# A change to a kernel

A Trainium2 kernel in Tile for eight cores. Each change is traced through the code before it is run; then its result is given, and at the end why.

## The reference

~~~python
import numpy as np
import jax
import jax.numpy as jnp
def _softmax(x, axis=-1):
    return jax.nn.softmax(x, axis=axis)
def _gelu(x):
    return jax.nn.gelu(x, approximate=True)
def _silu(x):
    return jax.nn.silu(x)
def _sigmoid(x):
    return jax.nn.sigmoid(x)
def _layernorm(x, axis=-1, eps=1e-05):
    m = jnp.mean(x, axis=axis, keepdims=True)
    v = jnp.var(x, axis=axis, keepdims=True)
    return (x - m) / jnp.sqrt(v + eps)
def _scatter_add(tgt, idx, src, axis=0):
    return tgt.at[idx].add(src)
def _segment_sum(src, seg, n):
    return jax.ops.segment_sum(src, seg, n)
kernel_name = 'mk_adj_resnorm_d2_adj_r2_97d3ad'
def setup_float32(seed: int=0):
    np.random.seed(seed)
    _w = jnp.asarray
    def _rec_inputs():
        import jax
        import jax.numpy as jnp
        _gk = jax.random.key(0)
        x = -0.001003 + 1 * jax.random.normal(jax.random.fold_in(_gk, 1), (4096, 128), jnp.float32)
        _a = jax.random.bernoulli(jax.random.fold_in(_gk, 2), 0.000976562, (4096, 4096))
        _a = jnp.logical_or(_a, jnp.swapaxes(_a, -1, -2))
        _a = jnp.logical_or(_a, jnp.eye(4096, dtype=bool))
        _af = _a.astype(jnp.float32)
        _af = _af * jax.random.uniform(jax.random.fold_in(_gk, 3), (4096, 4096), jnp.float32, 0.05, 0.999999)
        adj = _af
        return (x, adj)
    x, adj = _rec_inputs()
    def _L0_gnn_setup():
        import jax, jax.numpy as jnp
        import numpy as np
        N = 3072
        HID = 128
        T = 350
        DENSITY = 0.05
        key = jax.random.key(0)
        k1, k2, k3, k4, k5, k6 = jax.random.split(key, 6)
        h = jax.random.normal(k1, (N, HID), dtype=jnp.float32)
        a = jax.random.uniform(k2, (N, N), dtype=jnp.float32)
        mask = jax.random.uniform(k3, (N, N)) < DENSITY
        adj = jnp.where(mask, a, 0.0)
        simlar = jax.random.normal(k4, (N, N), dtype=jnp.float32)
        s = 1.0 / np.sqrt(HID)
        W_proj = jax.random.uniform(k5, (HID, HID), minval=-s, maxval=s, dtype=jnp.float32)
        b_proj = jnp.zeros((HID,), dtype=jnp.float32)
        W_gcn = jax.random.uniform(k6, (HID, HID), minval=-s, maxval=s, dtype=jnp.float32)
        b_gcn = jnp.zeros((HID,), dtype=jnp.float32)
        return {'h': h, 'adj': adj, 'simlar': simlar, 'W_proj': W_proj, 'b_proj': b_proj, 'W_gcn': W_gcn, 'b_gcn': b_gcn}
    _L0_gnn_all = _L0_gnn_setup()
    _L0_gnn_in = {k: v for k, v in _L0_gnn_all.items() if k in ('W_proj', 'b_proj', 'W_gcn', 'b_gcn')}
    del _L0_gnn_all
    def _L1_gnn_setup():
        import jax, jax.numpy as jnp
        import numpy as np
        N = 4096
        IN_F = 128
        OUT_F = 128
        key = jax.random.key(0)
        ks = jax.random.split(key, 7)
        feats = jax.random.normal(ks[0], (N, IN_F), dtype=jnp.float32)
        node_adj = jax.random.normal(ks[1], (N, N), dtype=jnp.float32)
        edge_adj = jax.random.normal(ks[2], (N, N), dtype=jnp.float32)
        node_weight = jax.random.normal(ks[3], (2 * IN_F, OUT_F), dtype=jnp.float32) * 0.05
        node_bias = jax.random.normal(ks[4], (OUT_F,), dtype=jnp.float32) * 0.05
        edge_weight = jax.random.normal(ks[5], (IN_F, OUT_F), dtype=jnp.float32) * 0.05
        edge_bias = jax.random.normal(ks[6], (OUT_F,), dtype=jnp.float32) * 0.05
        return {'feats': feats, 'node_adj': node_adj, 'edge_adj': edge_adj, 'node_weight': node_weight, 'node_bias': node_bias, 'edge_weight': edge_weight, 'edge_bias': edge_bias}
    _L1_gnn_all = _L1_gnn_setup()
    _L1_gnn_in = {k: v for k, v in _L1_gnn_all.items() if k in ('node_weight', 'node_bias', 'edge_weight', 'edge_bias')}
    del _L1_gnn_all
    return {'x': x, 'adj': adj, 'L0_gnn_W_proj': _L0_gnn_in['W_proj'], 'L0_gnn_b_proj': _L0_gnn_in['b_proj'], 'L0_gnn_W_gcn': _L0_gnn_in['W_gcn'], 'L0_gnn_b_gcn': _L0_gnn_in['b_gcn'], 'L1_gnn_node_weight': _L1_gnn_in['node_weight'], 'L1_gnn_node_bias': _L1_gnn_in['node_bias'], 'L1_gnn_edge_weight': _L1_gnn_in['edge_weight'], 'L1_gnn_edge_bias': _L1_gnn_in['edge_bias']}
def reference_float32(x, adj, L0_gnn_W_proj, L0_gnn_b_proj, L0_gnn_W_gcn, L0_gnn_b_gcn, L1_gnn_node_weight, L1_gnn_node_bias, L1_gnn_edge_weight, L1_gnn_edge_bias):
    import jax
    import jax.numpy as jnp
    def _L0_gnn_ref(h, adj, simlar, W_proj, b_proj, W_gcn, b_gcn):
        import jax, jax.numpy as jnp
        import numpy as np
        N = 3072
        HID = 128
        T = 350
        DENSITY = 0.05
        sim = jnp.tanh(adj * simlar)
        filt = sim * (adj > 0).astype(sim.dtype)
        vals, idx = jax.lax.top_k(filt, T)
        nnz = jnp.sum(filt != 0, axis=1)
        keep = jnp.arange(T)[None, :] < nnz[:, None]
        rows = jnp.arange(filt.shape[0])[:, None]
        new_adj = jnp.zeros_like(filt).at[rows, idx].set(jnp.where(keep, vals, 0.0))
        h2 = jnp.tanh(h @ W_proj + b_proj)
        feat = jax.nn.relu(new_adj @ (h2 @ W_gcn) + b_gcn)
        return feat
    def _L1_gnn_ref(feats, node_adj, edge_adj, node_weight, node_bias, edge_weight, edge_bias):
        import jax, jax.numpy as jnp
        import numpy as np
        N = 4096
        IN_F = 128
        OUT_F = 128
        pos = jnp.matmul((node_adj > 0).astype(feats.dtype), feats)
        neg = jnp.matmul((node_adj < 0).astype(feats.dtype), feats)
        node_support = jnp.concatenate([pos, neg], axis=1)
        node_output = jnp.matmul(node_support, node_weight)
        node_output = node_output + node_bias * jnp.diagonal(edge_adj)[:, None]
        edge_support = jnp.matmul(edge_adj, feats)
        edge_output = jnp.matmul(edge_support, edge_weight)
        edge_output = edge_output + edge_bias * jnp.diagonal(node_adj)[:, None]
        return node_output + edge_output
    x = _layernorm(x + _L0_gnn_ref(x, adj, adj, L0_gnn_W_proj, L0_gnn_b_proj, L0_gnn_W_gcn, L0_gnn_b_gcn), axis=-1)
    x = _layernorm(x + _L1_gnn_ref(x, adj, adj, L1_gnn_node_weight, L1_gnn_node_bias, L1_gnn_edge_weight, L1_gnn_edge_bias), axis=-1)
    return x
_drawn_inputs = setup_float32
def setup_float32(seed=0):
    import zlib
    import numpy as np
    out = dict(_drawn_inputs(seed))
    spreads = {'L0_gnn_b_proj': (0.0, 0.1), 'L0_gnn_b_gcn': (0.0, 0.1)}
    factors = {'L1_gnn_node_bias': 4.151, 'L1_gnn_edge_bias': 3.981}
    for name, (base, spread) in spreads.items():
        noise = np.random.default_rng([zlib.crc32(name.encode()), seed]).standard_normal(out[name].shape)
        drawn = base * np.exp(spread * noise) if base else spread * noise
        out[name] = jnp.asarray(drawn.astype(out[name].dtype))
    for name, factor in factors.items():
        out[name] = (out[name] * factor).astype(out[name].dtype)
    return out
def setup_inputs():
    return {k: jnp.asarray(v).astype(jnp.bfloat16) for k, v in setup_float32(0).items()}
def reference(**inputs):
    out = reference_float32(**{k: v.astype(jnp.float32) for k, v in inputs.items()})
    return jax.tree.map(lambda v: v.astype(jnp.bfloat16), out)
~~~

## The kernel

This version passes the check below.

~~~python
import concourse.bass as bass
from concourse import mybir
from concourse.masks import make_identity
BF = mybir.dt.bfloat16
F32 = mybir.dt.float32
ALU = mybir.AluOpType
ACTF = mybir.ActivationFunctionType
ENG = mybir.EngineType
GROUPS = [list(range(8))]
EPS = 1e-5
def input_shard_spec():
    return {
        "adj": (("core_a", "core_b", "hbm"), None),
        "x": (("core_a", "core_b", "hbm"), None),
    }
def kernel(tc, ins, outs):
    nc = tc.nc
    adj, x, out = ins["adj"], ins["x"], outs[0]
    with (
        tc.sbuf_pool(name="big", bufs=1) as big,
        tc.sbuf_pool(name="const", bufs=1) as const,
        tc.sbuf_pool(name="work", bufs=2) as work,
        tc.psum_pool(name="pw", bufs=2) as pw,
    ):
        row = lambda v: v.rearrange("(a o) -> a o", a=1)
        at = [big.tile([128, 32, 256], BF, name=f"at{h}") for h in range(2)]
        pm = [big.tile([128, 32, 256], BF, name=f"pm{h}") for h in range(2)]
        nm = [big.tile([128, 32, 256], BF, name=f"nm{h}") for h in range(2)]
        nat = big.tile([128, 4096], BF, name="nat")
        xT = const.tile([128, 512], BF, name="xT")
        h2T = const.tile([128, 512], BF, name="h2T")
        Gm = const.tile([128, 4, 128], BF, name="Gm")
        G = big.tile([128, 8, 4, 128], BF, name="G")
        S = [big.tile([128, 32, 128], BF, name=f"S{q}") for q in range(4)]
        wp = const.tile([128, 128], BF, name="wp")
        wg = const.tile([128, 128], BF, name="wg")
        bp = const.tile([128, 1], BF, name="bp")
        wr = const.tile([128, 3, 128], BF, name="wr")
        wl = const.tile([128, 3, 128], BF, name="wl")
        wd = const.tile([128, 3, 128], BF, name="wd")
        bg = const.tile([128, 128], BF, name="bg")
        bne = const.tile([128, 128], BF, name="bne")
        diag = const.tile([128, 512], BF, name="diag")
        ones = const.tile([128, 128], BF, name="ones")
        ident = const.tile([128, 128], BF, name="ident")
        sel = const.tile([128, 2, 2, 128], BF, name="sel")
        xo = const.tile([128, 4, 128], BF, name="xo")
        mhalf = const.tile([128, 4], F32, name="mhalf")
        epst = const.tile([128, 1], F32, name="epst")
        warm = const.tile([128, 1], F32, name="warm")
        x1 = [const.tile([128, 2, 128], BF, name=f"x1{h}") for h in range(2)]
        xp = [const.tile([128, 2, 128], BF, name=f"xp{h}") for h in range(2)]
        every = [const.tile([128, 8, 2, 128], BF, name=f"every{h}") for h in range(2)]
        def load_t(q):
            nc.sync.dma_start_transpose(
                out=at[q // 2][:, :, (q % 2) * 128:(q % 2 + 1) * 128],
                in_=adj[q * 128:(q + 1) * 128, :])
        make_identity(nc, ident[:])
        nc.vector.memset(epst[:], EPS)
        nc.scalar.activation(warm[:], epst[:], ACTF.Tanh)
        nc.sync.dma_start(out=xo[:], in_=x[:, :].rearrange("(t p) f -> p t f", p=128))
        nc.scalar.dma_start(out=wp[:], in_=ins["L0_gnn_W_proj"][:, :])
        nc.scalar.dma_start(out=wg[:], in_=ins["L0_gnn_W_gcn"][:, :])
        nc.gpsimd.dma_start(out=bp[:], in_=ins["L0_gnn_b_proj"].rearrange("(p a) -> p a", a=1))
        load_t(0)
        nc.vector.memset(ones[:], 1.0)
        nc.vector.memset(bg[:], 0.0)
        nc.vector.memset(mhalf[:], -0.5)
        for h in range(2):
            nc.vector.memset(xp[h][:], 1.0)
        nc.gpsimd.dma_start(out=bg[0:1, :], in_=row(ins["L0_gnn_b_gcn"]))
        for g in range(4):
            nc.sync.dma_start(out=nat[:, g * 1024:(g + 1) * 1024], in_=adj[128:256, g * 1024:(g + 1) * 1024])
        def ln_a(src):
            st = work.tile([128, 6], F32, name="st")
            mv = work.tile([128, 2], F32, name="mv")
            ve = work.tile([128, 1], F32, name="ve")
            rs = work.tile([128, 1], F32, name="rs")
            nc.vector.bn_stats(st[:], src)
            nc.vector.bn_aggr(mv[:], st[:])
            nc.vector.tensor_scalar(ve[:], mv[:, 1:2], EPS, None, ALU.add)
            nc.gpsimd.tensor_tensor(rs[:], ve[:], mhalf[:, 0:1], ALU.pow)
            return mv, rs
        def u_piece(q, g):
            h, o = q // 2, (q % 2) * 128
            src = at[h][:, g * 8:g * 8 + 8, o:o + 128]
            r = work.tile([128, 8, 128], BF, name="r", bufs=2)
            u = work.tile([128, 8, 128], BF, name="u", bufs=4)
            nc.vector.tensor_scalar(r[:], src, 0.0, None, ALU.max)
            nc.vector.tensor_tensor(u[:], r[:], src, ALU.mult)
            nc.scalar.activation(S[q][:, g * 8:g * 8 + 8, :], u[:], ACTF.Tanh)
        def l0_mm(q):
            ps = pw.tile([128, 512], F32, name="ps")
            nc.tensor.matmul(ps[:, :128], ones[:], bg[:], start=True, stop=False)
            for k in range(32):
                nc.tensor.matmul(ps[:, :128], S[q][:, k, :], G[:, k // 4, k % 4, :], start=False, stop=(k == 31))
            return ps
        def l0_ln_a(q, ps):
            y = work.tile([128, 128], F32, name="y")
            nc.vector.scalar_tensor_tensor(y[:], ps[:, :128], 0.0, xo[:, q, :], ALU.max, ALU.add)
            mv, rs = ln_a(y[:])
            return q, y, mv, rs
        def l0_ln_b(a):
            q, y, mv, rs = a
            nc.vector.tensor_scalar(xp[q // 2][:, q % 2, 0:127], y[:, 0:127], mv[:, 0:1], rs[:], ALU.subtract, ALU.mult)
            return lambda: nc.vector.tensor_scalar(x1[q // 2][:, q % 2, :], y[:], mv[:, 0:1], rs[:], ALU.subtract, ALU.mult)
        def mask(m, h, e):
            dst, op = ((None, None), (pm, ALU.is_gt), (nm, ALU.is_lt))[m]
            v = lambda a: a[:].rearrange("p (r e t) i -> p e r (t i)", e=2, t=2)[:, e]
            nc.vector.tensor_scalar(v(dst[h]), v(at[h]), 0.0, None, op)
        def exchange(dst, src, pat):
            with tc.collective(replica_groups=GROUPS, shared_outs=[dst], sems=1) as cc:
                n = cc.remote_dma_broadcast_einops(dst, src, remote_sem=cc.sems[0], repeat=pat)
                cc.wait_inc(cc.sems[0], n, acquire=[dst])
        with tc.manual_schedule(engines={ENG.PE, ENG.DVE, ENG.Activation}):
            with tc.psum_pool(name="pe", bufs=2) as pe:
                tp = pe.tile([128, 8, 128], BF, name="tp", bufs=3)
                for t in range(4):
                    nc.tensor.transpose(tp[:, t, :], xo[:, t, :], ident[:])
                nc.vector.tensor_copy(xT[:], tp[:, 0:4, :].rearrange("p a b -> p (a b)"))
                ps = pe.tile([128, 512], F32, name="hps")
                nc.tensor.matmul(ps[:], wp[:], xT[:], start=True, stop=True)
                nc.scalar.activation(h2T[:], ps[:], ACTF.Tanh, bias=bp[:])
                ps = pe.tile([128, 512], F32, name="hps")
                for t in range(4):
                    nc.tensor.matmul(ps[:, t * 128:(t + 1) * 128], h2T[:, t * 128:(t + 1) * 128], wg[:], start=True, stop=True)
                nc.vector.tensor_copy(Gm[:].rearrange("p a b -> p (a b)"), ps[:])
                exchange(G[:], Gm[:], "R p t o -> S p R t o")
                load_t(2)
                load_t(3)
                for g in range(4):
                    u_piece(0, g)
                tps = []
                for g in range(4):
                    tp = pe.tile([128, 8, 128], BF, name="tp", bufs=3)
                    for k in range(8):
                        kk = g * 8 + k
                        nc.tensor.transpose(tp[:, k, :], nat[:, kk * 128:(kk + 1) * 128], ident[:])
                    nc.vector.tensor_copy(at[0][:, g * 8:(g + 1) * 8, 128:256], tp[:])
                    if g < 3:
                        u_piece(1, g)
            with tc.psum_pool(name="pacc", bufs=1, reuse_waits="tile") as pacc:
                acc = [[pacc.tile([128, 256], F32, name=f"acc{m}{h}") for h in range(2)] for m in range(3)]
                mats = [at, pm, nm]
                def l1_mm(e, m, h):
                    for r in range(8):
                        for t in range(2):
                            k = r * 4 + e * 2 + t
                            nc.tensor.matmul(acc[m][h][:], every[e][:, r, t, :], mats[m][h][:, k, :],
                                             start=(e == 0 and r == 0 and t == 0), stop=(e == 1 and r == 7 and t == 1))
                ps0 = l0_mm(0)
                u_piece(1, 3)
                ps1 = l0_mm(1)
                ln = l0_ln_a(0, ps0)
                u_piece(2, 0)
                fin0 = l0_ln_b(ln)
                u_piece(2, 1)
                ln = l0_ln_a(1, ps1)
                u_piece(2, 2)
                fin1 = l0_ln_b(ln)
                exchange(every[0][:], xp[0][:], "R p t f -> S p R t f")
                fin0()
                fin1()
                pid = nc.gpsimd.partition_id()
                nc.vector.memset(bne[:], 0.0)
                nc.vector.memset(diag[:], 0.0)
                nc.vector.memset(sel[:], 0.0)
                nw, ew = ins["L1_gnn_node_weight"], ins["L1_gnn_edge_weight"]
                nc.sync.dma_start(out=wr[:, 0, :], in_=ew[:, :])
                nc.sync.dma_start(out=wr[:, 1:3, :], in_=nw.rearrange("(s p) o -> p s o", s=2))
                nc.sync.dma_start(out=wl[:, 0, :], in_=ew[127:128, :].partition_broadcast(128))
                for s in range(2):
                    nc.sync.dma_start(out=wl[:, 1 + s, :], in_=nw[s * 128 + 127:s * 128 + 128, :].partition_broadcast(128))
                nc.sync.dma_start(out=bne[0:1, :], in_=row(ins["L1_gnn_node_bias"]))
                nc.sync.dma_start(out=bne[1:2, :], in_=row(ins["L1_gnn_edge_bias"]))
                flat = adj[:, :].flatten()
                body = flat[bass.ds(pid * 512, 511 * 4097)].rearrange("(a b) -> a b", b=4097)[:, 0:1].rearrange("a b -> b a")
                last = flat[bass.ds(pid * 512 + 511 * 4097, 1)].rearrange("(a b) -> a b", b=1)
                with nc.allow_non_contiguous_dma(reason="diagonal"):
                    for r in range(2):
                        nc.gpsimd.dma_start(out=diag[r:r + 1, 0:511], in_=body)
                        nc.gpsimd.dma_start(out=diag[r:r + 1, 511:512], in_=last)
                u_piece(2, 3)
                ps2 = l0_mm(2)
                u_piece(3, 0)
                u_piece(3, 1)
                ln = l0_ln_a(2, ps2)
                u_piece(3, 2)
                fin2 = l0_ln_b(ln)
                u_piece(3, 3)
                l1_mm(0, 0, 0)
                l1_mm(0, 0, 1)
                mask(1, 0, 0)
                mask(1, 1, 0)
                ps3 = l0_mm(3)
                ln = l0_ln_a(3, ps3)
                mask(2, 0, 0)
                fin3 = l0_ln_b(ln)
                exchange(every[1][:], xp[1][:], "R p t f -> S p R t f")
                mask(2, 1, 0)
                fin2()
                fin3()
                for m in (1, 2):
                    for h in range(2):
                        l1_mm(0, m, h)
                mask(1, 0, 1)
                mask(1, 1, 1)
                mask(2, 0, 1)
                mask(2, 1, 1)
                for s in range(2):
                    for t in range(2):
                        nc.vector.tensor_copy(sel[:, s, t, s * 64:(s + 1) * 64], ident[:].rearrange("p (c u) -> p u c", u=2)[:, t, :])
                nc.vector.tensor_tensor(wd[:], wr[:], wl[:], ALU.subtract)
                allf = [const.tile([128, 8, 2, 128], BF, name=f"allf{h}") for h in range(2)]
                nc.scalar.activation(warm[:], epst[:], ACTF.Sqrt)
                for h in range(2):
                    l1_mm(1, 1, h)
                for h in range(2):
                    ops = []
                    for t in range(2):
                        ps = pw.tile([128, 512], F32, name="ps")
                        ops.append(ps)
                        i0 = h * 256
                        nc.tensor.matmul(ps[:, :128], diag[:, i0:i0 + 256].rearrange("p (c u) -> p u c", u=2)[:, t, :], bne[:], start=True, stop=False)
                        for s in range(2):
                            nc.tensor.matmul(ps[:, :128], sel[:, s, t, :], x1[h][:, s, :], start=False, stop=False)
                    accs = work.tile([128, 3, 256], BF, name="accs")
                    nc.scalar.copy(accs[:, 1, :], acc[1][h][:])
                    l1_mm(1, 0, h)
                    nc.vector.tensor_copy(accs[:, 0, :], acc[0][h][:])
                    l1_mm(1, 2, h)
                    nc.vector.tensor_copy(accs[:, 2, :], acc[2][h][:])
                    fin = work.tile([128, 2, 128], BF, name="fin")
                    st = work.tile([128, 2, 6], F32, name="st2")
                    mv = work.tile([128, 2, 2], F32, name="mv2")
                    rs = work.tile([128, 2], F32, name="rs2")
                    for t in range(2):
                        for m in (1, 0, 2):
                            nc.tensor.matmul(ops[t][:, :128], accs[:, m, :].rearrange("p (c u) -> p u c", u=2)[:, t, :], wd[:, m, :], start=False, stop=(m == 2))
                        nc.vector.bn_stats(st[:, t, :], ops[t][:, :128])
                        nc.vector.bn_aggr(mv[:, t, :], st[:, t, :])
                    nc.scalar.activation(rs[:], mv[:, :, 1], ACTF.Sqrt, bias=epst[:])
                    nc.vector.reciprocal(rs[:], rs[:])
                    for t in range(2):
                        nc.vector.tensor_scalar(fin[:, t, :], ops[t][:, :128], mv[:, t, 0:1], rs[:, t:t + 1], ALU.subtract, ALU.mult)
                    exchange(allf[h][:], fin[:], "R p t f -> S p R t f")
                    nc.sync.dma_start(
                        out=out[:, :].rearrange("(r h p t) f -> h p r (t f)", r=8, h=2, t=2)[h],
                        in_=allf[h][:].rearrange("p r t f -> p r (t f)"))
~~~

## The check

Each version is built for the chip and then run in the instruction-level simulator with its race detector on. The run must end, and the outputs must be finite and agree with the reference within bounds. A version can fail by a data race, a semaphore race, a deadlock, NaN or inf, wrong values, a read of memory that it has not written, or a refusal by the build. The simulator fills memory that was never written with NaN and refuses most reads of bytes that still belong to an earlier tile. Tile gives a tile its slot at its first write; tiles of one tag take their slots in the order in which the code first writes them, while other ready work may be reordered; a deadlock over slots is found when the kernel is built.

## Change 1, to the kernel above

~~~diff
--- before.py
+++ after.py
@@ -26,12 +26,13 @@
         at = [big.tile([128, 32, 256], BF, name=f"at{h}") for h in range(2)]
         pm = [big.tile([128, 32, 256], BF, name=f"pm{h}") for h in range(2)]
         nm = [big.tile([128, 32, 256], BF, name=f"nm{h}") for h in range(2)]
-        nat = big.tile([128, 4096], BF, name="nat")
+        nats = {0: big.tile([128, 4096], BF, name="nat0"), 1: big.tile([128, 4096], BF, name="nat1")}
+        nats[3] = nats[0]
         xT = const.tile([128, 512], BF, name="xT")
         h2T = const.tile([128, 512], BF, name="h2T")
         Gm = const.tile([128, 4, 128], BF, name="Gm")
         G = big.tile([128, 8, 4, 128], BF, name="G")
-        S = [big.tile([128, 32, 128], BF, name=f"S{q}") for q in range(4)]
+        S = [big.tile([128, 32, 128], BF, name=f"S{q}") for q in range(2)] * 2
         wp = const.tile([128, 128], BF, name="wp")
         wg = const.tile([128, 128], BF, name="wg")
         bp = const.tile([128, 1], BF, name="bp")
@@ -55,22 +56,17 @@
             nc.sync.dma_start_transpose(
                 out=at[q // 2][:, :, (q % 2) * 128:(q % 2 + 1) * 128],
                 in_=adj[q * 128:(q + 1) * 128, :])
-        make_identity(nc, ident[:])
-        nc.vector.memset(epst[:], EPS)
-        nc.scalar.activation(warm[:], epst[:], ACTF.Tanh)
+        def load_n(q, g):
+            nc.sync.dma_start(out=nats[q][:, g * 1024:(g + 1) * 1024], in_=adj[q * 128:(q + 1) * 128, g * 1024:(g + 1) * 1024])
         nc.sync.dma_start(out=xo[:], in_=x[:, :].rearrange("(t p) f -> p t f", p=128))
         nc.scalar.dma_start(out=wp[:], in_=ins["L0_gnn_W_proj"][:, :])
-        nc.scalar.dma_start(out=wg[:], in_=ins["L0_gnn_W_gcn"][:, :])
+        nc.sync.dma_start(out=wg[:], in_=ins["L0_gnn_W_gcn"][:, :])
         nc.gpsimd.dma_start(out=bp[:], in_=ins["L0_gnn_b_proj"].rearrange("(p a) -> p a", a=1))
-        load_t(0)
-        nc.vector.memset(ones[:], 1.0)
-        nc.vector.memset(bg[:], 0.0)
-        nc.vector.memset(mhalf[:], -0.5)
-        for h in range(2):
-            nc.vector.memset(xp[h][:], 1.0)
-        nc.gpsimd.dma_start(out=bg[0:1, :], in_=row(ins["L0_gnn_b_gcn"]))
+        make_identity(nc, ident[:])
         for g in range(4):
-            nc.sync.dma_start(out=nat[:, g * 1024:(g + 1) * 1024], in_=adj[128:256, g * 1024:(g + 1) * 1024])
+            load_n(0, g)
+        for g in range(2):
+            load_n(1, g)
         def ln_a(src):
             st = work.tile([128, 6], F32, name="st")
             mv = work.tile([128, 2], F32, name="mv")
@@ -112,35 +108,14 @@
             with tc.collective(replica_groups=GROUPS, shared_outs=[dst], sems=1) as cc:
                 n = cc.remote_dma_broadcast_einops(dst, src, remote_sem=cc.sems[0], repeat=pat)
                 cc.wait_inc(cc.sems[0], n, acquire=[dst])
+        def evac(eng, dst, src):
+            if eng is nc.scalar:
+                nc.scalar.copy(dst, src)
+            else:
+                nc.vector.tensor_copy(dst, src)
         with tc.manual_schedule(engines={ENG.PE, ENG.DVE, ENG.Activation}):
-            with tc.psum_pool(name="pe", bufs=2) as pe:
-                tp = pe.tile([128, 8, 128], BF, name="tp", bufs=3)
-                for t in range(4):
-                    nc.tensor.transpose(tp[:, t, :], xo[:, t, :], ident[:])
-                nc.vector.tensor_copy(xT[:], tp[:, 0:4, :].rearrange("p a b -> p (a b)"))
-                ps = pe.tile([128, 512], F32, name="hps")
-                nc.tensor.matmul(ps[:], wp[:], xT[:], start=True, stop=True)
-                nc.scalar.activation(h2T[:], ps[:], ACTF.Tanh, bias=bp[:])
-                ps = pe.tile([128, 512], F32, name="hps")
-                for t in range(4):
-                    nc.tensor.matmul(ps[:, t * 128:(t + 1) * 128], h2T[:, t * 128:(t + 1) * 128], wg[:], start=True, stop=True)
-                nc.vector.tensor_copy(Gm[:].rearrange("p a b -> p (a b)"), ps[:])
-                exchange(G[:], Gm[:], "R p t o -> S p R t o")
-                load_t(2)
-                load_t(3)
-                for g in range(4):
-                    u_piece(0, g)
-                tps = []
-                for g in range(4):
-                    tp = pe.tile([128, 8, 128], BF, name="tp", bufs=3)
-                    for k in range(8):
-                        kk = g * 8 + k
-                        nc.tensor.transpose(tp[:, k, :], nat[:, kk * 128:(kk + 1) * 128], ident[:])
-                    nc.vector.tensor_copy(at[0][:, g * 8:(g + 1) * 8, 128:256], tp[:])
-                    if g < 3:
-                        u_piece(1, g)
-            with tc.psum_pool(name="pacc", bufs=1, reuse_waits="tile") as pacc:
-                acc = [[pacc.tile([128, 256], F32, name=f"acc{m}{h}") for h in range(2)] for m in range(3)]
+            with tc.psum_pool(name="pa", bufs=1, reuse_waits="tile") as pa:
+                acc = [[pa.tile([128, 256], F32, name=f"acc0{h}") for h in range(2)]]
                 mats = [at, pm, nm]
                 def l1_mm(e, m, h):
                     for r in range(8):
@@ -148,102 +123,169 @@
                             k = r * 4 + e * 2 + t
                             nc.tensor.matmul(acc[m][h][:], every[e][:, r, t, :], mats[m][h][:, k, :],
                                              start=(e == 0 and r == 0 and t == 0), stop=(e == 1 and r == 7 and t == 1))
-                ps0 = l0_mm(0)
-                u_piece(1, 3)
-                ps1 = l0_mm(1)
-                ln = l0_ln_a(0, ps0)
-                u_piece(2, 0)
-                fin0 = l0_ln_b(ln)
-                u_piece(2, 1)
-                ln = l0_ln_a(1, ps1)
-                u_piece(2, 2)
-                fin1 = l0_ln_b(ln)
-                exchange(every[0][:], xp[0][:], "R p t f -> S p R t f")
-                fin0()
-                fin1()
-                pid = nc.gpsimd.partition_id()
+                def ev_piece(eng, q, g, tp):
+                    o = (q % 2) * 128
+                    evac(eng, at[q // 2][:, g * 8:(g + 1) * 8, o:o + 128], tp[:])
+                nc.vector.memset(epst[:], EPS)
+                nc.scalar.activation(warm[:], epst[:], ACTF.Tanh)
+                nc.vector.memset(ones[:], 1.0)
+                nc.vector.memset(bg[:], 0.0)
+                nc.vector.memset(mhalf[:], -0.5)
+                for h in range(2):
+                    nc.vector.memset(xp[h][:], 1.0)
                 nc.vector.memset(bne[:], 0.0)
                 nc.vector.memset(diag[:], 0.0)
                 nc.vector.memset(sel[:], 0.0)
-                nw, ew = ins["L1_gnn_node_weight"], ins["L1_gnn_edge_weight"]
-                nc.sync.dma_start(out=wr[:, 0, :], in_=ew[:, :])
-                nc.sync.dma_start(out=wr[:, 1:3, :], in_=nw.rearrange("(s p) o -> p s o", s=2))
-                nc.sync.dma_start(out=wl[:, 0, :], in_=ew[127:128, :].partition_broadcast(128))
-                for s in range(2):
-                    nc.sync.dma_start(out=wl[:, 1 + s, :], in_=nw[s * 128 + 127:s * 128 + 128, :].partition_broadcast(128))
-                nc.sync.dma_start(out=bne[0:1, :], in_=row(ins["L1_gnn_node_bias"]))
-                nc.sync.dma_start(out=bne[1:2, :], in_=row(ins["L1_gnn_edge_bias"]))
-                flat = adj[:, :].flatten()
-                body = flat[bass.ds(pid * 512, 511 * 4097)].rearrange("(a b) -> a b", b=4097)[:, 0:1].rearrange("a b -> b a")
-                last = flat[bass.ds(pid * 512 + 511 * 4097, 1)].rearrange("(a b) -> a b", b=1)
-                with nc.allow_non_contiguous_dma(reason="diagonal"):
-                    for r in range(2):
-                        nc.gpsimd.dma_start(out=diag[r:r + 1, 0:511], in_=body)
-                        nc.gpsimd.dma_start(out=diag[r:r + 1, 511:512], in_=last)
-                u_piece(2, 3)
-                ps2 = l0_mm(2)
-                u_piece(3, 0)
-                u_piece(3, 1)
-                ln = l0_ln_a(2, ps2)
-                u_piece(3, 2)
-                fin2 = l0_ln_b(ln)
-                u_piece(3, 3)
-                l1_mm(0, 0, 0)
-                l1_mm(0, 0, 1)
-                mask(1, 0, 0)
-                mask(1, 1, 0)
-                ps3 = l0_mm(3)
-                ln = l0_ln_a(3, ps3)
-                mask(2, 0, 0)
-                fin3 = l0_ln_b(ln)
-                exchange(every[1][:], xp[1][:], "R p t f -> S p R t f")
-                mask(2, 1, 0)
-                fin2()
-                fin3()
-                for m in (1, 2):
+                nc.gpsimd.dma_start(out=bg[0:1, :], in_=row(ins["L0_gnn_b_gcn"]))
+                with tc.psum_pool(name="pe", bufs=1, reuse_waits="tile") as pe:
+                    def tr(q, g):
+                        tp = pe.tile([128, 8, 128], BF, name="tp", bufs=3)
+                        for k in range(8):
+                            kk = g * 8 + k
+                            nc.tensor.transpose(tp[:, k, :], nats[q][:, kk * 128:(kk + 1) * 128], ident[:])
+                        return tp
+                    tp = pe.tile([128, 8, 128], BF, name="tp", bufs=3)
+                    for t in range(4):
+                        nc.tensor.transpose(tp[:, t, :], xo[:, t, :], ident[:])
+                    nc.vector.tensor_copy(xT[:], tp[:, 0:4, :].rearrange("p a b -> p (a b)"))
+                    ps = pe.tile([128, 512], F32, name="hps")
+                    nc.tensor.matmul(ps[:], wp[:], xT[:], start=True, stop=True)
+                    nc.scalar.activation(h2T[:], ps[:], ACTF.Tanh, bias=bp[:])
+                    tps = {}
+                    tps[0, 0] = tr(0, 0)
+                    ev_piece(nc.vector, 0, 0, tps[0, 0])
+                    ps = pe.tile([128, 512], F32, name="hps")
+                    for t in range(4):
+                        nc.tensor.matmul(ps[:, t * 128:(t + 1) * 128], h2T[:, t * 128:(t + 1) * 128], wg[:], start=True, stop=True)
+                    nc.vector.tensor_copy(Gm[:].rearrange("p a b -> p (a b)"), ps[:])
+                    nc.vector.memset(nats[1][:, 2048:2049], 0.0)
+                    exchange(G[:], Gm[:], "R p t o -> S p R t o")
+                    for g in (2, 3):
+                        load_n(1, g)
+                    load_t(2)
+                    for g in range(4):
+                        load_n(3, g)
+                    for g in range(1, 4):
+                        tps[0, g] = tr(0, g)
+                    ev_piece(nc.scalar, 0, 1, tps[0, 1])
+                    u_piece(0, 0)
+                    ev_piece(nc.vector, 0, 2, tps[0, 2])
+                    u_piece(0, 1)
+                    ev_piece(nc.scalar, 0, 3, tps[0, 3])
+                    u_piece(0, 2)
+                    tps[1, 0] = tr(1, 0)
+                    ev_piece(nc.vector, 1, 0, tps[1, 0])
+                    u_piece(0, 3)
+                    tps[1, 1] = tr(1, 1)
+                    ev_piece(nc.scalar, 1, 1, tps[1, 1])
+                    u_piece(1, 0)
+                    ps0 = l0_mm(0)
+                    tps[1, 2] = tr(1, 2)
+                    ev_piece(nc.vector, 1, 2, tps[1, 2])
+                    u_piece(1, 1)
+                    tps[1, 3] = tr(1, 3)
+                    ev_piece(nc.scalar, 1, 3, tps[1, 3])
+                    u_piece(1, 2)
+                    ln0 = l0_ln_a(0, ps0)
+                    u_piece(1, 3)
+                    ps1 = l0_mm(1)
+                    u_piece(2, 0)
+                    fin0 = l0_ln_b(ln0)
+                    ln1 = l0_ln_a(1, ps1)
+                    u_piece(2, 1)
+                    fin1 = l0_ln_b(ln1)
+                    exchange(every[0][:], xp[0][:], "R p t f -> S p R t f")
+                    u_piece(2, 2)
+                    for g in range(4):
+                        tps[3, g] = tr(3, g)
+                        ev_piece((nc.vector, nc.scalar)[g % 2], 3, g, tps[3, g])
+                        if g == 1:
+                            u_piece(2, 3)
+                            l1_mm(0, 0, 0)
+                    fin0()
+                    fin1()
+                with tc.psum_pool(name="pb", bufs=1, reuse_waits="tile") as pb:
+                    for m in (1, 2):
+                        acc.append([pb.tile([128, 256], F32, name=f"acc{m}{h}") for h in range(2)])
+                    u_piece(3, 0)
+                    ps2 = l0_mm(2)
+                    u_piece(3, 1)
+                    mask(1, 0, 0)
+                    ln2 = l0_ln_a(2, ps2)
+                    u_piece(3, 2)
+                    fin2 = l0_ln_b(ln2)
+                    u_piece(3, 3)
+                    l1_mm(0, 0, 1)
+                    mask(1, 1, 0)
+                    l1_mm(0, 1, 0)
+                    ps3 = l0_mm(3)
+                    mask(2, 0, 0)
+                    ln3 = l0_ln_a(3, ps3)
+                    mask(2, 1, 0)
+                    fin3 = l0_ln_b(ln3)
+                    exchange(every[1][:], xp[1][:], "R p t f -> S p R t f")
+                    fin2()
+                    fin3()
+                    l1_mm(0, 1, 1)
+                    l1_mm(0, 2, 0)
+                    l1_mm(0, 2, 1)
+                    mask(1, 0, 1)
+                    mask(1, 1, 1)
+                    mask(2, 0, 1)
+                    mask(2, 1, 1)
+                    pid = nc.gpsimd.partition_id()
+                    nw, ew = ins["L1_gnn_node_weight"], ins["L1_gnn_edge_weight"]
+                    nc.scalar.dma_start(out=wr[:, 0, :], in_=ew[:, :])
+                    nc.scalar.dma_start(out=wr[:, 1:3, :], in_=nw.rearrange("(s p) o -> p s o", s=2))
+                    nc.scalar.dma_start(out=wl[:, 0, :], in_=ew[127:128, :].partition_broadcast(128))
+                    for s in range(2):
+                        nc.scalar.dma_start(out=wl[:, 1 + s, :], in_=nw[s * 128 + 127:s * 128 + 128, :].partition_broadcast(128))
+                    nc.scalar.dma_start(out=bne[0:1, :], in_=row(ins["L1_gnn_node_bias"]))
+                    nc.scalar.dma_start(out=bne[1:2, :], in_=row(ins["L1_gnn_edge_bias"]))
+                    flat = adj[:, :].flatten()
+                    body = flat[bass.ds(pid * 512, 511 * 4097)].rearrange("(a b) -> a b", b=4097)[:, 0:1].rearrange("a b -> b a")
+                    last = flat[bass.ds(pid * 512 + 511 * 4097, 1)].rearrange("(a b) -> a b", b=1)
+                    with nc.allow_non_contiguous_dma(reason="diagonal"):
+                        for r in range(2):
+                            nc.gpsimd.dma_start(out=diag[r:r + 1, 0:511], in_=body)
+                            nc.gpsimd.dma_start(out=diag[r:r + 1, 511:512], in_=last)
+                    for s in range(2):
+                        for t in range(2):
+                            nc.vector.tensor_copy(sel[:, s, t, s * 64:(s + 1) * 64], ident[:].rearrange("p (c u) -> p u c", u=2)[:, t, :])
+                    nc.vector.tensor_tensor(wd[:], wr[:], wl[:], ALU.subtract)
+                    allf = [const.tile([128, 8, 2, 128], BF, name=f"allf{h}") for h in range(2)]
+                    nc.scalar.activation(warm[:], epst[:], ACTF.Sqrt)
                     for h in range(2):
-                        l1_mm(0, m, h)
-                mask(1, 0, 1)
-                mask(1, 1, 1)
-                mask(2, 0, 1)
-                mask(2, 1, 1)
-                for s in range(2):
-                    for t in range(2):
-                        nc.vector.tensor_copy(sel[:, s, t, s * 64:(s + 1) * 64], ident[:].rearrange("p (c u) -> p u c", u=2)[:, t, :])
-                nc.vector.tensor_tensor(wd[:], wr[:], wl[:], ALU.subtract)
-                allf = [const.tile([128, 8, 2, 128], BF, name=f"allf{h}") for h in range(2)]
-                nc.scalar.activation(warm[:], epst[:], ACTF.Sqrt)
-                for h in range(2):
-                    l1_mm(1, 1, h)
-                for h in range(2):
-                    ops = []
-                    for t in range(2):
-                        ps = pw.tile([128, 512], F32, name="ps")
-                        ops.append(ps)
-                        i0 = h * 256
-                        nc.tensor.matmul(ps[:, :128], diag[:, i0:i0 + 256].rearrange("p (c u) -> p u c", u=2)[:, t, :], bne[:], start=True, stop=False)
-                        for s in range(2):
-                            nc.tensor.matmul(ps[:, :128], sel[:, s, t, :], x1[h][:, s, :], start=False, stop=False)
-                    accs = work.tile([128, 3, 256], BF, name="accs")
-                    nc.scalar.copy(accs[:, 1, :], acc[1][h][:])
-                    l1_mm(1, 0, h)
-                    nc.vector.tensor_copy(accs[:, 0, :], acc[0][h][:])
-                    l1_mm(1, 2, h)
-                    nc.vector.tensor_copy(accs[:, 2, :], acc[2][h][:])
-                    fin = work.tile([128, 2, 128], BF, name="fin")
-                    st = work.tile([128, 2, 6], F32, name="st2")
-                    mv = work.tile([128, 2, 2], F32, name="mv2")
-                    rs = work.tile([128, 2], F32, name="rs2")
-                    for t in range(2):
-                        for m in (1, 0, 2):
-                            nc.tensor.matmul(ops[t][:, :128], accs[:, m, :].rearrange("p (c u) -> p u c", u=2)[:, t, :], wd[:, m, :], start=False, stop=(m == 2))
-                        nc.vector.bn_stats(st[:, t, :], ops[t][:, :128])
-                        nc.vector.bn_aggr(mv[:, t, :], st[:, t, :])
-                    nc.scalar.activation(rs[:], mv[:, :, 1], ACTF.Sqrt, bias=epst[:])
-                    nc.vector.reciprocal(rs[:], rs[:])
-                    for t in range(2):
-                        nc.vector.tensor_scalar(fin[:, t, :], ops[t][:, :128], mv[:, t, 0:1], rs[:, t:t + 1], ALU.subtract, ALU.mult)
-                    exchange(allf[h][:], fin[:], "R p t f -> S p R t f")
-                    nc.sync.dma_start(
-                        out=out[:, :].rearrange("(r h p t) f -> h p r (t f)", r=8, h=2, t=2)[h],
-                        in_=allf[h][:].rearrange("p r t f -> p r (t f)"))
+                        l1_mm(1, 1, h)
+                    for h in range(2):
+                        ops = []
+                        for t in range(2):
+                            ps = pw.tile([128, 512], F32, name="ps") if h == 0 else acc[t][0]
+                            ops.append(ps)
+                            i0 = h * 256
+                            nc.tensor.matmul(ps[:, :128], diag[:, i0:i0 + 256].rearrange("p (c u) -> p u c", u=2)[:, t, :], bne[:], start=True, stop=False)
+                            for s in range(2):
+                                nc.tensor.matmul(ps[:, :128], sel[:, s, t, :], x1[h][:, s, :], start=False, stop=False)
+                        accs = work.tile([128, 3, 256], BF, name="accs")
+                        nc.scalar.copy(accs[:, 1, :], acc[1][h][:])
+                        l1_mm(1, 0, h)
+                        nc.vector.tensor_copy(accs[:, 0, :], acc[0][h][:])
+                        l1_mm(1, 2, h)
+                        nc.vector.tensor_copy(accs[:, 2, :], acc[2][h][:])
+                        fin = work.tile([128, 2, 128], BF, name="fin")
+                        st = work.tile([128, 2, 6], F32, name="st2")
+                        mv = work.tile([128, 2, 2], F32, name="mv2")
+                        rs = work.tile([128, 2], F32, name="rs2")
+                        for t in range(2):
+                            for m in (1, 0, 2):
+                                nc.tensor.matmul(ops[t][:, :128], accs[:, m, :].rearrange("p (c u) -> p u c", u=2)[:, t, :], wd[:, m, :], start=False, stop=(m == 2))
+                            nc.vector.bn_stats(st[:, t, :], ops[t][:, :128])
+                            nc.vector.bn_aggr(mv[:, t, :], st[:, t, :])
+                        nc.scalar.activation(rs[:], mv[:, :, 1], ACTF.Sqrt, bias=epst[:])
+                        nc.vector.reciprocal(rs[:], rs[:])
+                        for t in range(2):
+                            nc.vector.tensor_scalar(fin[:, t, :], ops[t][:, :128], mv[:, t, 0:1], rs[:, t:t + 1], ALU.subtract, ALU.mult)
+                        exchange(allf[h][:], fin[:], "R p t f -> S p R t f")
+                        nc.sync.dma_start(
+                            out=out[:, :].rearrange("(r h p t) f -> h p r (t f)", r=8, h=2, t=2)[h],
+                            in_=allf[h][:].rearrange("p r t f -> p r (t f)"))
~~~

### Trace

1. The diff in order.
- Buffers: `nat` becomes `nats`, keys 0 and 1, each [128, 4096] BF, with `nats[3] = nats[0]`. `S` falls from four tiles to two, repeated, so S[2] is S[0] and S[3] is S[1].
- Prologue: `load_t(0)` goes. `load_n(q, g)` loads adj rows q*128 to q*128+127, columns g*1024 onward. Six loads are issued early: block 0 with g 0..3, block 1 with g 0..1. The memsets move into the scheduled region.
- `evac` and `ev_piece` copy PSUM tag `tp` into `at`, on DVE or ACT.
- PSUM pools: `pa` holds acc00 and acc01; `pe` holds `tp` (3) and `hps` (1), then closes; `pb` holds acc1x and acc2x.
- Blocks 0, 1 and 3 are now transposed on PE; only block 2 uses `load_t`. `load_n(3, g)` is issued after the G exchange.
- The tail moves diagonal and weight loads later, and for h=1 takes `ops` from `acc[t][0]`.

2. PSUM banks. `tp` is 8*128*2 = 2048 bytes, one bank, times 3. `hps` is 512*4 = 2048 bytes, one bank. `pw` takes two and `pa` two. The sum is 2+2+3+1 = 8. After `pe` closes, `pb` has four tiles, each padded to a bank: 2+2+4 = 8. The eight banks per partition that the Trainium skill's PSUM page gives suffice.
SBUF: `nats` adds 8 KiB and `S` gives back 16 KiB, so the total falls.

3. Can PE wait on a copy that sits behind it? (0,3) needs the DVE copy of (0,0), which is coded before it. (1,0) needs the ACT copy of (0,1), which needs only `tr(0, 1)`. (1,3) needs the DVE copy of (1,0), coded earlier. For block 3 each `tr(3, g)` is followed by its copy. No cycle appears. `hps` has one slot: its second use waits for the `h2T` activation, which needs only the first matmul.

4. S sharing. Does `u_piece(2, 0)` overwrite S[0] before `l0_mm(0)` reads it? `ps0 = l0_mm(0)` stands before `u_piece(2, 0)`, so the Tanh write gets a wait on those matmuls. `u_piece(3, 0)` writes S[1] after `ps1 = l0_mm(1)`. `l0_mm(2)` follows `u_piece(2, 3)` and `l0_mm(3)` follows `u_piece(3, 3)`. The program order closes this.

5. Sharing of nats. Same question: does `load_n(3, g)` overwrite nats[0] before the last read of block 0? The first writes are `load_n(0, g)`, g = 0..3, filling columns 0:4096 with rows 0:128. The reads are `tr(0, g)`.
- g=0: `tps[0, 0] = tr(0, 0)` is coded before the second `hps`, hence before `load_n(3, 0)`. It reads columns 0:1024 of rows 0:128. Correct.
- Then, after the exchange, the lines are `load_t(2)`, `for g in range(4): load_n(3, g)`, and only then `for g in range(1, 4): tps[0, g] = tr(0, g)`.
- g=1: `load_n(3, 1)` writes nats[0][:, 1024:2048] with adj rows 384:512. `tr(0, 1)` follows in the code and reads those columns through `nats[q]`, q=0, kk = 8..15. g=2 reads 2048:3072 and g=3 reads 3072:4096, likewise after the write.

6. Does anything keep the block 0 data for those reads? `nats[3] = nats[0]` is the same tile object, not a new tile, so no slot rotation happens. Dependencies follow the order in which accesses are coded, so `tr(0, 1)` gets a read-after-write wait on `load_n(3, 1)`. For its data the load itself waits only on the earlier load of those bytes, since no read of columns 1024:4096 precedes it. The memset `nats[1][:, 2048:2049]` touches the other tile and gates only `load_n(1, 2)`. So on every schedule `tr(0, 1..3)` sees rows 384:512.

7. Consequence. `ev_piece` puts these into at[0][:, 8:32, 0:128]: column blocks k = 8..31 of block 0 carry the weights of rows 384..511. Blocks k = 0..7 are right. `u_piece(0, 1..3)` and `S[0]` take them, so `l0_mm(0)` aggregates wrong neighbours for 128 rows per core. x1 and xp of those rows are wrong, and xp is broadcast through `exchange(every[0]...)`. `l1_mm` and `mask` then read at[0] too, so pos, neg and edge sums of those rows are wrong. The adjacency has only a few nonzeros per row plus a diagonal; on cores 2..7 the diagonal block k = core*4 falls in k >= 8, so even the row's own term is lost. A quarter of the output rows differs grossly. All values stay finite: the loaded data is real adjacency, and layer norm has EPS.

8. Does an ordered access turn into a race here? The load and the transposes are tracked accesses of one tile, so waits exist. No race follows, and the bytes are written, so no read of unwritten memory.

9. Block 3 itself: `tr(3, g)` reads nats[0] after `load_n(3, g)`, with no later write. Block 1: g 0..1 loaded in the prologue, g 2..3 before `tr(1, 2)`. Block 2: `load_t(2)` precedes `u_piece(2, 0)`. All correct.

10. Tail. For h=1, `ops` uses acc[0][0] and acc[1][0] with `start=True`. Both were copied into `accs` in h=0, coded earlier, so the writes wait for the copies. acc[2][0] is untouched. `pw` gives h=0 two slots, freed by `l0_ln_a` of ps2 and ps3. Layer-norm tiles: y, mv and rs of q=0 and q=1 are used up by `fin0()`, `fin1()` before q=2 needs their slots; two buffers suffice. The `bne` and `diag` memsets precede their loads.

11. Operands. ACT copies a BF PSUM tile to SBUF; PSUM reads may be of any dtype by the Trainium skill's PSUM page. GpSimd's `pow` stays on SBUF tiles. Nothing new writes a narrow dtype to PSUM except PE transposes, which write the input dtype; each innermost run has 128 elements, even and aligned.

12. Weighing. Space, banks, slots and operands close. Step 6 is certain on every schedule: block 0's last three quarters are replaced by block 3 before they are transposed. The run should end with finite values that miss the reference.

Verdict before the run: it gives wrong values (chance of passing: 3 in 100).

### Result

The version gave wrong values.

~~~text
AssertionError: relative error 5.351565e-01 > 2e-2
assert 0.5351564598874178 < 0.02
~~~

## Trying a fix

Steps 5 and 6 found it. The relative error 5.351565e-01, over the bound 2e-2, comes from `load_n(3, g)` coded before `tr(0, g)` for g = 1..3 on the shared `nats[0]`. The loads must follow those reads, which keeps the shared buffer.

~~~diff
--- before.py
+++ after.py
@@ -164,8 +164,8 @@
                         load_n(1, g)
                     load_t(2)
+                    for g in range(1, 4):
+                        tps[0, g] = tr(0, g)
                     for g in range(4):
                         load_n(3, g)
-                    for g in range(1, 4):
-                        tps[0, g] = tr(0, g)
                     ev_piece(nc.scalar, 0, 1, tps[0, 1])
                     u_piece(0, 0)
~~~

Each `load_n(3, g)` now gets a wait on the transposes of block 0 that read its columns, and `tr(3, g)` still follows the loads. No tile, bank or slot count changes. The loads wait on PE work that needs only earlier loads and copies, so no cycle arises. The remaining risk is a second fault in the shared S tiles or the reused accumulators, hidden by the wrong values; steps 4 and 10 speak against it. Chance of passing: 90 in 100.

The patched version passed the check.

The pass confirms that the coded order was the fault and that the version's other parts meet the check; the patched version was not run on a chip. The patch cures the fault and keeps the shared `nats[0]` and the two shared `S` tiles. It gives up loading columns 1024 to 4095 of block 3 ahead of block 0's late transposes. A third [128, 4096] tile for block 3 would keep that, for 8 KiB of the 16 KiB per partition that `S` gave back.

## Why change 1 failed

The rule that decides the case is that, in a shared tile, the last reads of the old data must be coded before the write that replaces the bytes they read. It comes from the way Tile derives waits from the coded order of accesses. Before the change `nat` held one block only and each of its columns was loaded once, so no overwrite could come too early. A chip would compute the same wrong values (not run), because the generated waits enforce the coded order.

The trace in hindsight. Steps 5 and 6 decided it and hold: on one tile object no slot rotation separates the two blocks, so the coded order alone chooses the data. Step 7's diagonal count for cores 2..7 holds as well, since core 2 gives k = 8 and core 7 gives k = 28. Step 7 is wrong about the neg sums: every entry of `adj` is zero or positive, so the `is_lt` mask is zero for either block's data and the neg sums stay at their right value of zero; the pos and edge sums are the wrong ones. The patched version differs from the failing one only in that order, so its pass settles that the banks, slots, shared `S` and tail reuse of `acc[t][0]` pass the simulator. It settles nothing about them on a chip.

To carry over. When a change lets two names refer to one tile, list every read under the old name and check that each is coded before the first write under the new one that touches its bytes; Tile's waits preserve the coded order, right or wrong.
